# Pair-0 one-hot lookups widened to two batch pairs for the first feature set, with the id spreading, emb bank order and turn order reworked to match

A Trainium2 kernel in raw Bass, reviewed for correctness before it was run.

## The reference

~~~python
import numpy as np
import jax
import jax.numpy as jnp
def _softmax(x, axis=-1):
    return jax.nn.softmax(x, axis=axis)
def _gelu(x):
    return jax.nn.gelu(x, approximate=True)
def _silu(x):
    return jax.nn.silu(x)
def _sigmoid(x):
    return jax.nn.sigmoid(x)
def _layernorm(x, axis=-1, eps=1e-05):
    m = jnp.mean(x, axis=axis, keepdims=True)
    v = jnp.var(x, axis=axis, keepdims=True)
    return (x - m) / jnp.sqrt(v + eps)
def _scatter_add(tgt, idx, src, axis=0):
    return tgt.at[idx].add(src)
def _segment_sum(src, seg, n):
    return jax.ops.segment_sum(src, seg, n)
kernel_name = 'mk_dlrm_tower_d1_rec_r8_f699b3'
def setup_inputs(seed: int=0):
    np.random.seed(seed)
    _w = jnp.asarray
    def _rec_inputs():
        import jax
        import jax.numpy as jnp
        _tk = jax.random.key(seed)
        dense_ctx = jax.random.normal(jax.random.fold_in(_tk, 190), (2048, 16), jnp.float32)
        ids = jnp.stack([jax.random.randint(jax.random.fold_in(_tk, 200 + f), (2048,), 0, v, jnp.int32) for f, v in enumerate([125000, 12500, 12500, 1000, 12500, 1000, 12500, 1000, 1000, 12500, 1250, 1000, 12500, 1000, 1000, 1000, 1250, 12500, 1250, 12500, 12500, 1250, 1000, 1000, 1000, 1000, 1000])], axis=1)
        tbl_0 = 0.05 * jax.random.normal(jax.random.fold_in(_tk, 500 + 0), (125000, 128), jnp.float32)
        tbl_1 = 0.05 * jax.random.normal(jax.random.fold_in(_tk, 500 + 1), (12500, 128), jnp.float32)
        tbl_2 = 0.05 * jax.random.normal(jax.random.fold_in(_tk, 500 + 2), (12500, 128), jnp.float32)
        tbl_3 = 0.05 * jax.random.normal(jax.random.fold_in(_tk, 500 + 3), (1000, 128), jnp.float32)
        tbl_4 = 0.05 * jax.random.normal(jax.random.fold_in(_tk, 500 + 4), (12500, 128), jnp.float32)
        tbl_5 = 0.05 * jax.random.normal(jax.random.fold_in(_tk, 500 + 5), (1000, 128), jnp.float32)
        tbl_6 = 0.05 * jax.random.normal(jax.random.fold_in(_tk, 500 + 6), (12500, 128), jnp.float32)
        tbl_7 = 0.05 * jax.random.normal(jax.random.fold_in(_tk, 500 + 7), (1000, 128), jnp.float32)
        tbl_8 = 0.05 * jax.random.normal(jax.random.fold_in(_tk, 500 + 8), (1000, 128), jnp.float32)
        tbl_9 = 0.05 * jax.random.normal(jax.random.fold_in(_tk, 500 + 9), (12500, 128), jnp.float32)
        tbl_10 = 0.05 * jax.random.normal(jax.random.fold_in(_tk, 500 + 10), (1250, 128), jnp.float32)
        tbl_11 = 0.05 * jax.random.normal(jax.random.fold_in(_tk, 500 + 11), (1000, 128), jnp.float32)
        tbl_12 = 0.05 * jax.random.normal(jax.random.fold_in(_tk, 500 + 12), (12500, 128), jnp.float32)
        tbl_13 = 0.05 * jax.random.normal(jax.random.fold_in(_tk, 500 + 13), (1000, 128), jnp.float32)
        tbl_14 = 0.05 * jax.random.normal(jax.random.fold_in(_tk, 500 + 14), (1000, 128), jnp.float32)
        tbl_15 = 0.05 * jax.random.normal(jax.random.fold_in(_tk, 500 + 15), (1000, 128), jnp.float32)
        tbl_16 = 0.05 * jax.random.normal(jax.random.fold_in(_tk, 500 + 16), (1250, 128), jnp.float32)
        tbl_17 = 0.05 * jax.random.normal(jax.random.fold_in(_tk, 500 + 17), (12500, 128), jnp.float32)
        tbl_18 = 0.05 * jax.random.normal(jax.random.fold_in(_tk, 500 + 18), (1250, 128), jnp.float32)
        tbl_19 = 0.05 * jax.random.normal(jax.random.fold_in(_tk, 500 + 19), (12500, 128), jnp.float32)
        tbl_20 = 0.05 * jax.random.normal(jax.random.fold_in(_tk, 500 + 20), (12500, 128), jnp.float32)
        tbl_21 = 0.05 * jax.random.normal(jax.random.fold_in(_tk, 500 + 21), (1250, 128), jnp.float32)
        tbl_22 = 0.05 * jax.random.normal(jax.random.fold_in(_tk, 500 + 22), (1000, 128), jnp.float32)
        tbl_23 = 0.05 * jax.random.normal(jax.random.fold_in(_tk, 500 + 23), (1000, 128), jnp.float32)
        tbl_24 = 0.05 * jax.random.normal(jax.random.fold_in(_tk, 500 + 24), (1000, 128), jnp.float32)
        tbl_25 = 0.05 * jax.random.normal(jax.random.fold_in(_tk, 500 + 25), (1000, 128), jnp.float32)
        tbl_26 = 0.05 * jax.random.normal(jax.random.fold_in(_tk, 500 + 26), (1000, 128), jnp.float32)
        _rk = jax.random.fold_in(_tk, 7)
        W_top1 = 0.0521996 * jax.random.normal(jax.random.fold_in(_tk, 801), (367, 512), jnp.float32)
        W_top2 = 0.0441942 * jax.random.normal(jax.random.fold_in(_tk, 802), (512, 256), jnp.float32)
        W_top3 = 0.0625 * jax.random.normal(jax.random.fold_in(_tk, 803), (256, 1), jnp.float32)
        b_top1 = jnp.zeros((512,), jnp.float32)
        b_top2 = jnp.zeros((256,), jnp.float32)
        return (dense_ctx, ids, tbl_0, tbl_1, tbl_2, tbl_3, tbl_4, tbl_5, tbl_6, tbl_7, tbl_8, tbl_9, tbl_10, tbl_11, tbl_12, tbl_13, tbl_14, tbl_15, tbl_16, tbl_17, tbl_18, tbl_19, tbl_20, tbl_21, tbl_22, tbl_23, tbl_24, tbl_25, tbl_26, W_top1, b_top1, W_top2, b_top2, W_top3)
    dense_ctx, ids, tbl_0, tbl_1, tbl_2, tbl_3, tbl_4, tbl_5, tbl_6, tbl_7, tbl_8, tbl_9, tbl_10, tbl_11, tbl_12, tbl_13, tbl_14, tbl_15, tbl_16, tbl_17, tbl_18, tbl_19, tbl_20, tbl_21, tbl_22, tbl_23, tbl_24, tbl_25, tbl_26, W_top1, b_top1, W_top2, b_top2, W_top3 = _rec_inputs()
    def _L0_rec_setup():
        import jax, jax.numpy as jnp
        import numpy as np
        NUM_FEATURES = 27
        EMBED_DIM = 128
        BATCH = 4096
        key = jax.random.key(seed)
        inputs = jax.random.normal(key, (BATCH, NUM_FEATURES, EMBED_DIM), dtype=jnp.float32)
        return {'inputs': inputs}
    _L0_rec_all = _L0_rec_setup()
    _L0_rec_in = {k: v for k, v in _L0_rec_all.items() if k in ()}
    del _L0_rec_all
    return {'dense_ctx': dense_ctx, 'ids': ids, 'tbl_0': tbl_0, 'tbl_1': tbl_1, 'tbl_2': tbl_2, 'tbl_3': tbl_3, 'tbl_4': tbl_4, 'tbl_5': tbl_5, 'tbl_6': tbl_6, 'tbl_7': tbl_7, 'tbl_8': tbl_8, 'tbl_9': tbl_9, 'tbl_10': tbl_10, 'tbl_11': tbl_11, 'tbl_12': tbl_12, 'tbl_13': tbl_13, 'tbl_14': tbl_14, 'tbl_15': tbl_15, 'tbl_16': tbl_16, 'tbl_17': tbl_17, 'tbl_18': tbl_18, 'tbl_19': tbl_19, 'tbl_20': tbl_20, 'tbl_21': tbl_21, 'tbl_22': tbl_22, 'tbl_23': tbl_23, 'tbl_24': tbl_24, 'tbl_25': tbl_25, 'tbl_26': tbl_26, 'W_top1': W_top1, 'b_top1': b_top1, 'W_top2': W_top2, 'b_top2': b_top2, 'W_top3': W_top3}
def reference(dense_ctx, ids, tbl_0, tbl_1, tbl_2, tbl_3, tbl_4, tbl_5, tbl_6, tbl_7, tbl_8, tbl_9, tbl_10, tbl_11, tbl_12, tbl_13, tbl_14, tbl_15, tbl_16, tbl_17, tbl_18, tbl_19, tbl_20, tbl_21, tbl_22, tbl_23, tbl_24, tbl_25, tbl_26, W_top1, b_top1, W_top2, b_top2, W_top3):
    import jax
    import jax.numpy as jnp
    def _L0_rec_ref(inputs):
        import jax, jax.numpy as jnp
        import numpy as np
        NUM_FEATURES = 27
        EMBED_DIM = 128
        BATCH = 4096
        interactions = jnp.einsum('bnd,bmd->bnm', inputs, inputs)
        n = inputs.shape[1]
        i, j = jnp.triu_indices(n, k=1)
        return interactions[:, i, j]
    e = jnp.stack([tbl_0[ids[:, 0]], tbl_1[ids[:, 1]], tbl_2[ids[:, 2]], tbl_3[ids[:, 3]], tbl_4[ids[:, 4]], tbl_5[ids[:, 5]], tbl_6[ids[:, 6]], tbl_7[ids[:, 7]], tbl_8[ids[:, 8]], tbl_9[ids[:, 9]], tbl_10[ids[:, 10]], tbl_11[ids[:, 11]], tbl_12[ids[:, 12]], tbl_13[ids[:, 13]], tbl_14[ids[:, 14]], tbl_15[ids[:, 15]], tbl_16[ids[:, 16]], tbl_17[ids[:, 17]], tbl_18[ids[:, 18]], tbl_19[ids[:, 19]], tbl_20[ids[:, 20]], tbl_21[ids[:, 21]], tbl_22[ids[:, 22]], tbl_23[ids[:, 23]], tbl_24[ids[:, 24]], tbl_25[ids[:, 25]], tbl_26[ids[:, 26]]], axis=1)
    z = _L0_rec_ref(e)
    z = z.reshape(z.shape[0], -1)
    h = jnp.concatenate([z, dense_ctx], axis=1)
    h = jnp.maximum(h @ W_top1 + b_top1, 0.0)
    h = jnp.maximum(h @ W_top2 + b_top2, 0.0)
    y = h @ W_top3
    return y
_drawn_inputs = setup_inputs
def setup_inputs(seed=0):
    import zlib
    import numpy as np
    out = dict(_drawn_inputs(seed))
    spreads = {'b_top1': (0.0, 0.1), 'b_top2': (0.0, 0.1)}
    factors = {}
    for name, (base, spread) in spreads.items():
        noise = np.random.default_rng([zlib.crc32(name.encode()), seed]).standard_normal(out[name].shape)
        drawn = base * np.exp(spread * noise) if base else spread * noise
        out[name] = jnp.asarray(drawn.astype(out[name].dtype))
    for name, factor in factors.items():
        out[name] = (out[name] * factor).astype(out[name].dtype)
    return out
~~~

## The kernel before

This version passed the check below.

~~~python
from contextlib import ExitStack
import numpy as np
import concourse.bass as bass
from concourse import mybir
F32 = mybir.dt.float32
F32R = mybir.dt.float32r
I32 = mybir.dt.int32
ALU = mybir.AluOpType
ACT = mybir.ActivationFunctionType
P = 128
BATCH = 2048
NF = 27
DIM = 128
DENSE = 16
HID1, HID2 = 512, 256
M1, M2 = HID1 // P, HID2 // P
TILES = 2
PAIR = TILES * P
PAIRS = BATCH // PAIR
LAST = PAIRS - 1
VOCAB_ONEHOT = 1000
ROWS = 125
ROWS_PER = VOCAB_ONEHOT // ROWS
ONEHOT = [3, 5, 7, 8, 11, 13, 14, 15, 22, 23]
GATHERED = [f for f in range(NF) if f not in ONEHOT]
NG, NO = len(GATHERED), len(ONEHOT)
SLOT_FEATURE = GATHERED + ONEHOT
ONEHOT_RING = 3
SET = NO // 2
LOOKUPS = [(0, 0, 1), (1, 0, 1), (0, 1, 2), (1, 1, 1), (1, 2, 2), (0, 3, 2), (1, 4, 2), (0, 5, 2), (1, 6, 2), (0, 7, 1)]
IDS_PARTS = ((0, 3), (3, SET))
EMB_BANKS = 3
TURNS_A_BANK = 4
TURN_BANKS = -(-NG // TURNS_A_BANK)
def list_lookups():
    out, pieces = [], 0
    for group, p0, pairs in LOOKUPS:
        for k in range(group * SET, (group + 1) * SET):
            out.append((p0, k, p0, pairs, pieces))
            pieces += pairs
    return out
LOOKUP_LIST = list_lookups()
def list_banks():
    out = []
    for p in range(PAIRS):
        looks = [("look", i) for i, lookup in enumerate(LOOKUP_LIST) if lookup[0] == p]
        turns = [[("turn", p * TILES + t, n) for n in range(TURN_BANKS)] for t in range(TILES)]
        cut = len(looks) * 3 // 5
        out += looks[:cut] + turns[0] + looks[cut:] + turns[1]
    return out
BANK_LIST = list_banks()
BANK_INDEX = {bank: i for i, bank in enumerate(BANK_LIST)}
HALVES, ABREAST = 2, 2
QUARTERS = HALVES * ABREAST
GROUPS = P // QUARTERS
GRAM_COLS = ABREAST * NF
HALF_ROWS = P // HALVES
GRAM_PART = HALF_ROWS + GRAM_COLS
GROUPS_A_BANK = 8
GRAM_BANKS = 2
TILE_GRAMS = GROUPS // GROUPS_A_BANK
PAIR_GRAMS = TILES * TILE_GRAMS
RUN = TILES * GROUPS
SHIFTS = 14
FIRSTS = NF - 1
STEP_FIRSTS = (9, 9, 8)
STEPS = len(STEP_FIRSTS)
DENSE_PART = 96
MLP_CHUNKS = M1 + M2 + 1
STAGES = 4
NQ = P
QUAD = 1
DENSE_COLUMN = (STEPS - 1) * P + DENSE_PART
def product_place(first, shift):
    step = min(first // STEP_FIRSTS[0], STEPS - 1)
    place = (shift - 1) * STEP_FIRSTS[step] + first - step * STEP_FIRSTS[0]
    if step == STEPS - 1 and place >= DENSE_PART:
        place += DENSE
    return step, place
def folded_pairs():
    seen, out = set(), []
    for first in range(FIRSTS):
        for shift in range(1, SHIFTS + 1):
            row, other = divmod(first * NF + first + shift, NF)
            pair = frozenset((row, other))
            if pair in seen:
                continue
            seen.add(pair)
            step, place = product_place(first, shift)
            slot = row if place >= row else row - NF
            out.append((step * P + place - slot, slot, other))
    assert len(out) == NF * (NF - 1) // 2
    return out
def build(nc, dense_t, ids_rows, ids_onehot, gathered_tables, onehot_tables, w1, w2, w3, b1, b2, out):
    with ExitStack() as ctx:
        def sb(name, shape, dt=F32):
            return ctx.enter_context(nc.sbuf_tensor(name, shape, dt))
        def sem(name):
            return ctx.enter_context(nc.semaphore(name))
        def bank(name):
            return ctx.enter_context(nc.psum_tensor(name, [P, 512], F32))
        idx = sb("idx", [P, PAIRS, TILES * NG], I32)
        ids_b = sb("ids_b", [P, SET * TILES * PAIR], I32)
        rows = sb("rows", [P, TILES, NG, DIM])
        emb = sb("emb", [P, TILES, P, NF])
        gram = sb("gram", [P, ABREAST, NF, RUN])
        z = sb("z", [P, STEPS, PAIR])
        table_hi = sb("table_hi", [P, NO, ROWS_PER, DIM], F32R)
        table_lo = sb("table_lo", [P, NO, ROWS_PER, DIM], F32R)
        onehot = sb("onehot", [P, ONEHOT_RING, ROWS_PER * PAIR], F32R)
        row_id_i = sb("row_id_i", [P, ROWS_PER], I32)
        ident = sb("ident", [P, P])
        w1_sb = sb("w1_sb", [P, STEPS, HID1])
        w2_sb = sb("w2_sb", [P, M1, HID2])
        w3_sb = sb("w3_sb", [P, M2])
        b1_sb = sb("b1_sb", [P, M1])
        b2_sb = sb("b2_sb", [P, M2])
        dense = sb("dense", [P, 2, PAIR])
        held = sb("held", [P, SET, PAIR])
        h1 = sb("h1", [P, M1, PAIR])
        h2 = sb("h2", [P, M2, PAIR])
        y = sb("y", [1, 2, PAIR])
        products = nc.dram_tensor("products", (2, NF, NF, QUARTERS, RUN), F32)
        last_products = nc.dram_tensor("last_products", (TILES, NF, NF, QUARTERS, GROUPS), F32)
        part = ROWS_PER * DIM
        gram_flat = gram[:, :, :, :].rearrange("p s j g -> p (s j g)")
        stages = [gram_flat[0:ROWS, k * part:(k + 1) * part] for k in range(STAGES - 1)]
        stages.append(h1[0:ROWS, :, :].rearrange("p m b -> p (m b)"))
        first_ids_i = z[0:NO, 0, :].bitcast(I32)
        first_ids = z[0:NO, 1, :]
        emb_ps = [bank(f"emb_ps{i}") for i in range(EMB_BANKS)]
        gram_ps = [bank(f"gram_ps{i}") for i in range(GRAM_BANKS)]
        mlp_ps = [bank(f"mlp_ps{i}") for i in range(2)]
        row_id = bank("row_id")
        spread_ps = [ps[:, c0:c0 + PAIR] for ps in mlp_ps for c0 in (0, PAIR)]
        HALF_TABLE = part // GRAM_BANKS
        idx_loaded = [sem(f"idx_loaded{i}") for i in range(2)]
        ids_first = sem("ids_first")
        ids_first_f = sem("ids_first_f")
        ids_spread = sem("ids_spread")
        ids_loaded = [sem(f"ids_loaded{i}") for i in range(len(IDS_PARTS))]
        table_loaded = [sem(f"table_loaded{i}") for i in range(NO)]
        weights_loaded = sem("weights_loaded")
        dense_loaded = [sem(f"dense_loaded{i}") for i in range(2)]
        dense_placed = sem("dense_placed")
        held_taken = sem("held_taken")
        held_placed = sem("held_placed")
        gathered = [[sem(f"gathered{t}_{i}") for i in range(TURN_BANKS)] for t in range(TILES)]
        ident_steps = sem("ident_steps")
        table_rounded = sem("table_rounded")
        table_shown = sem("table_shown")
        table_split = sem("table_split")
        numbered = sem("numbered")
        onehot_ready = sem("onehot_ready")
        onehot_read = sem("onehot_read")
        turned = sem("turned")
        emb_taken = sem("emb_taken")
        gram_full = sem("gram_full")
        gram_taken = sem("gram_taken")
        products_out = sem("products_out")
        z_loaded = sem("z_loaded")
        last_z_loaded = [sem(f"last_z_loaded{t}") for t in range(TILES)]
        last_products_out = [sem(f"last_products_out{t}") for t in range(TILES)]
        mlp_full = sem("mlp_full")
        mlp_taken = sem("mlp_taken")
        y_stored = [sem(f"y_stored{i}") for i in range(2)]
        Z_LOADS = STEPS + 1
        ROW_PARTS = ((0, 16), (16, NF))
        TABLE_PARTS = ((0, 120), (120, ROWS))
        def turn_bank(n):
            return n * TURNS_A_BANK, min(TURNS_A_BANK, NG - n * TURNS_A_BANK)
        def turns_before(p, t, n=0):
            return (p * TILES + t) * TURN_BANKS + n
        def pieces_by(i):
            return LOOKUP_LIST[i][4] + LOOKUP_LIST[i][3]
        def tile_end(p, t):
            last = BANK_INDEX[("turn", p * TILES + t, TURN_BANKS - 1)]
            looks = [BANK_INDEX[("look", i)] for i, lookup in enumerate(LOOKUP_LIST) if lookup[0] == p]
            return max([last] + looks) + 1
        def ids_place(i):
            _, k, _, pairs, _ = LOOKUP_LIST[i]
            part = 0 if k % SET < IDS_PARTS[0][1] else 1
            first = IDS_PARTS[part][0]
            c0 = first * TILES * PAIR + (k % SET - first) * pairs * PAIR
            return part, c0, c0 + pairs * PAIR
        block = ctx.enter_context(nc.Block())
        @block.sync
        def _(sp):
            def load_ids(n, part):
                group, p0, pairs = LOOKUPS[n]
                k0, k1 = IDS_PARTS[part]
                if n > 2:
                    sp.wait_ge(onehot_ready, pieces_by((n - 1) * SET + k1 - 1))
                c0 = k0 * TILES * PAIR
                width = pairs * PAIR
                sp.dma_start(ids_b[:, c0:c0 + (k1 - k0) * width].rearrange("p (k b) -> p k b", b=width),
                             ids_onehot[group * SET + k0:group * SET + k1, p0 * PAIR:p0 * PAIR + width]
                             .partition_broadcast(P)).then_inc(ids_loaded[part], 16)
            def load_dense(p):
                if p >= 2:
                    sp.wait_ge(dense_placed, p - 1)
                sp.dma_start(dense[DENSE_PART:DENSE_PART + DENSE, p % 2, :], dense_t[:, p * PAIR:(p + 1) * PAIR]
                             ).then_inc(dense_loaded[p % 2], 16)
            def load_table(n):
                if n >= STAGES:
                    sp.wait_ge(table_split, (n - STAGES + 1) * GRAM_BANKS)
                table = onehot_tables[n].rearrange("(p j) d -> p (j d)", j=ROWS_PER)
                for p0, p1 in TABLE_PARTS:
                    sp.dma_start(stages[n % STAGES][p0:p1, :], table[p0:p1, :]).then_inc(table_loaded[n], 16)
            def store_products(p):
                sp.wait_ge(gram_taken, (p + 1) * PAIR_GRAMS)
                for q in range(QUARTERS):
                    half, s = divmod(q, ABREAST)
                    row = half * HALF_ROWS + s * NF
                    sp.dma_start(products[p % 2, :, :, q, :], gram[row:row + NF, s, :, :]).then_inc(products_out, 16)
            def entries(p, step, shift0, shift1):
                first = step * STEP_FIRSTS[0]
                offset = (p % 2) * NF * NF * PAIR + (first * (NF + 1) + shift0) * PAIR
                return bass.AP(products, offset, [[PAIR, shift1 - shift0], [(NF + 1) * PAIR, STEP_FIRSTS[step]],
                                                  [1, PAIR]])
            def store_tile(t):
                sp.wait_ge(gram_taken, LAST * PAIR_GRAMS + (t + 1) * TILE_GRAMS)
                for q in range(QUARTERS):
                    half, s = divmod(q, ABREAST)
                    row = half * HALF_ROWS + s * NF
                    for f0, f1 in ROW_PARTS:
                        sp.dma_start(last_products[t, f0:f1, :, q, :],
                                     gram[row + f0:row + f1, s, :, t * GROUPS:(t + 1) * GROUPS]
                                     ).then_inc(last_products_out[t], 16)
            def tile_entries(t, step, shift0, shift1):
                first = step * STEP_FIRSTS[0]
                offset = t * NF * NF * P + (first * (NF + 1) + shift0) * P
                return bass.AP(last_products, offset, [[P, shift1 - shift0], [(NF + 1) * P, STEP_FIRSTS[step]], [1, P]])
            def load_tile_z(t):
                sp.wait_ge(mlp_full, (LAST - 1) * MLP_CHUNKS + M1)
                sp.wait_ge(last_products_out[t], QUARTERS * len(ROW_PARTS) * 16)
                c0 = t * P
                for step in range(STEPS - 1):
                    n = STEP_FIRSTS[step] * SHIFTS
                    sp.dma_start(z[0:n, step, c0:c0 + P], tile_entries(t, step, 1, SHIFTS + 1)
                                 ).then_inc(last_z_loaded[t], 16)
                split = 1 + DENSE_PART // STEP_FIRSTS[-1]
                sp.dma_start(z[0:DENSE_PART, STEPS - 1, c0:c0 + P], tile_entries(t, STEPS - 1, 1, split)
                             ).then_inc(last_z_loaded[t], 16)
                sp.dma_start(z[DENSE_PART + DENSE:P, STEPS - 1, c0:c0 + P],
                             tile_entries(t, STEPS - 1, split, SHIFTS + 1)).then_inc(last_z_loaded[t], 16)
            def load_z(p):
                if p > 0:
                    sp.wait_ge(mlp_full, (p - 1) * MLP_CHUNKS + M1)
                sp.wait_ge(products_out, (p + 1) * QUARTERS * 16)
                for step in range(STEPS - 1):
                    n = STEP_FIRSTS[step] * SHIFTS
                    sp.dma_start(z[0:n, step, :], entries(p, step, 1, SHIFTS + 1)).then_inc(z_loaded, 16)
                split = 1 + DENSE_PART // STEP_FIRSTS[-1]
                sp.dma_start(z[0:DENSE_PART, STEPS - 1, :], entries(p, STEPS - 1, 1, split)).then_inc(z_loaded, 16)
                sp.dma_start(z[DENSE_PART + DENSE:P, STEPS - 1, :],
                             entries(p, STEPS - 1, split, SHIFTS + 1)).then_inc(z_loaded, 16)
            def store_y(p):
                sp.wait_ge(mlp_taken, (p + (2 if p == LAST else 1)) * MLP_CHUNKS)
                sp.dma_start(out[p * PAIR:(p + 1) * PAIR, :].rearrange("n o -> o n"), y[:, p % 2, :]
                             ).then_inc(y_stored[p % 2], 16)
            sp.dma_start(idx[:, 0, :], ids_rows[0, :, :]).then_inc(idx_loaded[0], 16)
            sp.dma_start(first_ids_i, ids_onehot[:, 0:PAIR]).then_inc(ids_first, 16)
            for n in range(NO):
                load_table(n)
            sp.dma_start(idx[:, 1:PAIRS, :], ids_rows[1:PAIRS, :, :].rearrange("a p f -> p a f")
                         ).then_inc(idx_loaded[1], 16)
            for dst, src in ((w1_sb, w1), (w2_sb, w2), (w3_sb, w3), (b1_sb, b1), (b2_sb, b2)):
                sp.dma_start(dst[:], src).then_inc(weights_loaded, 16)
            load_dense(0)
            load_dense(1)
            for part in range(len(IDS_PARTS)):
                load_ids(2, part)
            for p in range(PAIRS):
                if p > 0:
                    store_products(p - 1)
                    load_z(p - 1)
                    if p + 1 < PAIRS:
                        load_dense(p + 1)
                for n, lookup in enumerate(LOOKUPS):
                    if n > 2 and LOOKUPS[n - 1][1] == p:
                        for part in range(len(IDS_PARTS)):
                            load_ids(n, part)
                if 0 < p < PAIRS - 1:
                    store_y(p - 1)
            store_tile(0)
            load_tile_z(0)
            store_y(LAST - 1)
            store_tile(1)
            load_tile_z(1)
            store_y(LAST)
            for par in range(2):
                sp.wait_ge(y_stored[par], 16 * (PAIRS // 2))
        @block.gpsimd
        def _(pool):
            nc.gpsimd.memset(ident[:], 0.0).then_inc(ident_steps, 1)
            nc.gpsimd.iota(row_id_i[:], pattern=[[1, ROWS_PER]], base=0,
                           channel_multiplier=ROWS_PER).then_inc(ident_steps, 1)
            pool.wait_ge(ident_steps, 2)
            nc.gpsimd.affine_select(out=ident[:], in_=ident[:], compare_op=ALU.not_equal, fill=1.0,
                                    base=0, pattern=[[-1, P]], channel_multiplier=1).then_inc(ident_steps, 1)
            for p in range(PAIRS):
                if p < 2:
                    pool.wait_ge(idx_loaded[p], 16)
                for t in range(TILES):
                    for n in range(TURN_BANKS):
                        if p > 0:
                            pool.wait_ge(turned, turns_before(p - 1, t, n + 1))
                        first, size = turn_bank(n)
                        for f in range(first, first + size):
                            col = t * NG + f
                            pool.indirect_dma_start(
                                out=rows[:, t, f, :], out_offset=None, in_=gathered_tables[f],
                                in_offset=bass.IndirectOffsetOnAxis(ap=idx[:, p, col:col + 1], axis=0),
                            ).then_inc(gathered[t][n], 16)
        @block.tensor
        def _(pe):
            def free_emb_bank(bank):
                b = BANK_INDEX[bank]
                if b >= EMB_BANKS:
                    pe.wait_ge(emb_taken, b - EMB_BANKS + 1)
                return emb_ps[b % EMB_BANKS]
            def look_up(i):
                _, k, p0, pairs, piece = LOOKUP_LIST[i]
                ps = free_emb_bank(("look", i))
                if i < NO:
                    pe.wait_ge(table_split, (k + 1) * GRAM_BANKS)
                chunks = ROWS_PER // pairs
                width = pairs * PAIR
                for part in range(pairs):
                    pe.wait_ge(onehot_ready, piece + part + 1)
                    columns = onehot[0:ROWS, (piece + part) % ONEHOT_RING, :].rearrange("p (j b) -> p j b", b=width)
                    for c in range(chunks):
                        j = part * chunks + c
                        nc.tensor.matmul(ps[:, 0:width], table_hi[0:ROWS, k, j, :], columns[:, c, :],
                                         start=j == 0, stop=False)
                        last = nc.tensor.matmul(ps[:, 0:width], table_lo[0:ROWS, k, j, :], columns[:, c, :],
                                                start=False, stop=j == ROWS_PER - 1)
                    last.then_inc(onehot_read, 1)
            def turn(p, t):
                for n in range(TURN_BANKS):
                    ps = free_emb_bank(("turn", p * TILES + t, n))
                    first, size = turn_bank(n)
                    pe.wait_ge(gathered[t][n], (p + 1) * 16 * size)
                    for f in range(size):
                        last = nc.tensor.transpose(ps[:, f * P:(f + 1) * P], rows[:, t, first + f, :], ident[:])
                    last.then_inc(turned, 1)
            def gram_products(p, t):
                pe.wait_ge(emb_taken, tile_end(p, t))
                for i in range(TILE_GRAMS):
                    a = p * PAIR_GRAMS + t * TILE_GRAMS + i
                    if a >= GRAM_BANKS:
                        pe.wait_ge(gram_taken, a - GRAM_BANKS + 1)
                    ps = gram_ps[a % GRAM_BANKS]
                    for b in range(GROUPS_A_BANK):
                        group = i * GROUPS_A_BANK + b
                        for half in range(HALVES):
                            first = group * QUARTERS + half * ABREAST
                            samples = emb[:, t, first:first + ABREAST, :].rearrange("d s f -> d (s f)")
                            last = nc.tensor.matmul(
                                ps[half * HALF_ROWS:half * HALF_ROWS + GRAM_COLS, b * GRAM_COLS:(b + 1) * GRAM_COLS],
                                samples, samples, start=True, stop=True)
                    last.then_inc(gram_full, 1)
            def free_mlp_bank(chunk):
                if chunk >= 2:
                    pe.wait_ge(mlp_taken, chunk - 1)
                return mlp_ps[chunk % 2]
            def layer1(p, chunk, c0, c1):
                pe.wait_ge(dense_placed, p + 1)
                for m in range(M1):
                    ps = free_mlp_bank(chunk + m)
                    for s in range(STEPS):
                        k = P if s == STEPS - 1 else STEP_FIRSTS[s] * SHIFTS
                        last = nc.tensor.matmul(ps[:, 0:c1 - c0], w1_sb[0:k, s, m * P:(m + 1) * P], z[0:k, s, c0:c1],
                                                start=s == 0, stop=s == STEPS - 1)
                    last.then_inc(mlp_full, 1)
            def layer2(chunk, c0, c1):
                pe.wait_ge(mlp_taken, chunk + M1)
                for m in range(M2):
                    ps = free_mlp_bank(chunk + M1 + m)
                    for k in range(M1):
                        last = nc.tensor.matmul(ps[:, 0:c1 - c0], w2_sb[:, k, m * P:(m + 1) * P], h1[:, k, c0:c1],
                                                start=k == 0, stop=k == M1 - 1)
                    last.then_inc(mlp_full, 1)
            def layer3(chunk, c0, c1):
                pe.wait_ge(mlp_taken, chunk + M1 + M2)
                ps = free_mlp_bank(chunk + M1 + M2)
                for k in range(M2):
                    last = nc.tensor.matmul(ps[0:1, 0:c1 - c0], w3_sb[:, k:k + 1], h2[:, k, c0:c1],
                                            start=k == 0, stop=k == M2 - 1)
                last.then_inc(mlp_full, 1)
            def spread_ids(k):
                nc.tensor.matmul(spread_ps[k % len(spread_ps)][0:ROWS, :],
                                 ident[0:NO, k:k + 1].broadcast_to([NO, ROWS]), first_ids,
                                 start=True, stop=True).then_inc(ids_spread, 1)
            pe.wait_ge(ident_steps, 3)
            pe.wait_ge(ids_first_f, 1)
            for k in range(len(spread_ps)):
                spread_ids(k)
            for p in range(PAIRS):
                looks = [i for i, lookup in enumerate(LOOKUP_LIST) if lookup[0] == p]
                for i in looks:
                    if i == looks[len(looks) * 3 // 5]:
                        turn(p, 0)
                    look_up(i)
                    if i % 2 == 1 and i + len(spread_ps) <= NO + 1:
                        for k in range(i + 3, min(i + 5, NO)):
                            spread_ids(k)
                if p == LAST:
                    gram_products(p, 0)
                if p > 0:
                    if p == 1:
                        pe.wait_ge(weights_loaded, 5 * 16)
                    chunk = (p - 1) * MLP_CHUNKS
                    pe.wait_ge(z_loaded, p * Z_LOADS * 16)
                    layer1(p - 1, chunk, 0, PAIR)
                if p < LAST:
                    turn(p, 1)
                if p > 0:
                    layer2(chunk, 0, PAIR)
                if p < LAST:
                    gram_products(p, 0)
                if p > 0:
                    layer3(chunk, 0, PAIR)
                if p == LAST:
                    turn(p, 1)
                gram_products(p, 1)
            for t in range(TILES):
                chunk = (LAST + t) * MLP_CHUNKS
                pe.wait_ge(last_z_loaded[t], Z_LOADS * 16)
                layer1(LAST, chunk, t * P, (t + 1) * P)
                layer2(chunk, t * P, (t + 1) * P)
                layer3(chunk, t * P, (t + 1) * P)
        @block.vector
        def _(dve):
            def make_onehot(i, part):
                _, k, p0, pairs, piece = LOOKUP_LIST[i]
                width = pairs * PAIR
                chunks = ROWS_PER // pairs
                if i < NO:
                    dve.wait_ge(ids_spread, k // 2 * 2 + 2)
                    ids, row = spread_ps[k % len(spread_ps)][0:ROWS, :], row_id_i
                else:
                    loaded, c0, c1 = ids_place(i)
                    dve.wait_ge(ids_loaded[loaded], (i // SET - 1) * 16)
                    ids, row = ids_b[0:ROWS, c0:c1], row_id
                seq = piece + part
                if seq >= ONEHOT_RING:
                    dve.wait_ge(onehot_read, seq - ONEHOT_RING + 1)
                operands = [ids.unsqueeze(1).broadcast_to([ROWS, chunks, width]),
                            row[0:ROWS, part * chunks:(part + 1) * chunks].unsqueeze(2).broadcast_to(
                                [ROWS, chunks, width])]
                if i < NO:
                    operands.reverse()
                nc.vector.tensor_tensor(
                    onehot[0:ROWS, seq % ONEHOT_RING, :].rearrange("p (j b) -> p j b", b=width),
                    *operands, ALU.is_equal).then_inc(onehot_ready, 1)
            dve.wait_ge(ids_first, 16)
            nc.vector.tensor_copy(first_ids, first_ids_i).then_inc(ids_first_f, 1)
            dve.wait_ge(ident_steps, 2)
            nc.vector.tensor_copy(row_id[:, 0:ROWS_PER], row_id_i[:]).then_inc(numbered, 1)
            dve.wait_ge(numbered, 1)
            for n in range(NO):
                make_onehot(n, 0)
                dve.wait_ge(table_loaded[n], 16 * len(TABLE_PARTS))
                for i in range(GRAM_BANKS):
                    dve.wait_ge(table_shown, n * GRAM_BANKS + i + 1)
                    c0 = i * HALF_TABLE
                    nc.vector.tensor_tensor(
                        table_lo[0:ROWS, n, :, :].rearrange("p j d -> p (j d)")[:, c0:c0 + HALF_TABLE],
                        stages[n % STAGES][:, c0:c0 + HALF_TABLE], gram_ps[i][0:ROWS, 0:HALF_TABLE],
                        ALU.subtract).then_inc(table_split, 1)
            for i in range(NO, len(LOOKUP_LIST)):
                for part in range(LOOKUP_LIST[i][3]):
                    make_onehot(i, part)
        @block.scalar
        def _(act):
            def round_table(n):
                act.wait_ge(table_loaded[n], 16 * len(TABLE_PARTS))
                rounded = table_hi[0:ROWS, n, :, :].rearrange("p j d -> p (j d)")
                nc.scalar.copy(rounded, stages[n % STAGES]).then_inc(table_rounded, 1)
            def show_table(n):
                rounded = table_hi[0:ROWS, n, :, :].rearrange("p j d -> p (j d)")
                act.wait_ge(table_rounded, n + 1)
                for i in range(GRAM_BANKS):
                    if n > 0:
                        act.wait_ge(table_split, (n - 1) * GRAM_BANKS + i + 1)
                    c0 = i * HALF_TABLE
                    nc.scalar.copy(gram_ps[i][0:ROWS, 0:HALF_TABLE], rounded[:, c0:c0 + HALF_TABLE].bitcast(F32)
                                   ).then_inc(table_shown, 1)
            def take_lookup(i):
                _, k, _, pairs, _ = LOOKUP_LIST[i]
                act.wait_ge(onehot_read, pieces_by(i))
                ps = emb_ps[BANK_INDEX[("look", i)] % EMB_BANKS]
                if pairs == 2:
                    nc.scalar.copy(held[:, k % SET, :], ps[:, PAIR:2 * PAIR]).then_inc(held_taken, 1)
                nc.scalar.copy(emb[:, :, :, NG + k], ps[:, 0:PAIR].rearrange("d (t b) -> d t b", t=TILES)
                               ).then_inc(emb_taken, 1)
            def place_held(p):
                for n, (group, p0, pairs) in enumerate(LOOKUPS):
                    if p0 == p - 1 and pairs == 2:
                        act.wait_ge(held_taken, sum(pairs - 1 for _, _, pairs in LOOKUPS[:n + 1]) * SET)
                        slot = NG + group * SET
                        nc.scalar.copy(emb[:, :, :, slot:slot + SET].rearrange("d t b f -> d (t b) f"),
                                       held[:, :, :].rearrange("d f b -> d b f")).then_inc(held_placed, 1)
                        act.wait_ge(held_placed, sum(pairs - 1 for _, _, pairs in LOOKUPS[:n + 1]))
            def take_turned(p, t):
                for n in range(TURN_BANKS):
                    act.wait_ge(turned, turns_before(p, t, n + 1))
                    first, size = turn_bank(n)
                    ps = emb_ps[BANK_INDEX[("turn", p * TILES + t, n)] % EMB_BANKS]
                    nc.scalar.copy(emb[:, t, :, first:first + size],
                                   ps[:, 0:size * P].rearrange("d (f b) -> d b f", f=size)).then_inc(emb_taken, 1)
            def take_gram(p, t):
                if t == 0 and p > 0:
                    act.wait_ge(products_out, p * QUARTERS * 16)
                for i in range(TILE_GRAMS):
                    a = p * PAIR_GRAMS + t * TILE_GRAMS + i
                    act.wait_ge(gram_full, a + 1)
                    g0 = t * GROUPS + i * GROUPS_A_BANK
                    nc.scalar.copy(
                        gram[0:GRAM_PART, :, :, g0:g0 + GROUPS_A_BANK].rearrange("r s j g -> r (s j) g"),
                        gram_ps[a % GRAM_BANKS][0:GRAM_PART, 0:GROUPS_A_BANK * GRAM_COLS].rearrange(
                            "r (g c) -> r c g", c=GRAM_COLS)).then_inc(gram_taken, 1)
            def take_layer1(chunk, c0, c1):
                for m in range(M1):
                    act.wait_ge(mlp_full, chunk + m + 1)
                    nc.scalar.activation(h1[:, m, c0:c1], mlp_ps[(chunk + m) % 2][:, 0:c1 - c0], ACT.Relu,
                                         bias=b1_sb[:, m:m + 1]).then_inc(mlp_taken, 1)
            def take_layer2(chunk, c0, c1):
                for m in range(M2):
                    act.wait_ge(mlp_full, chunk + M1 + m + 1)
                    nc.scalar.activation(h2[:, m, c0:c1], mlp_ps[(chunk + M1 + m) % 2][:, 0:c1 - c0], ACT.Relu,
                                         bias=b2_sb[:, m:m + 1]).then_inc(mlp_taken, 1)
            def take_layer3(p, chunk, c0, c1):
                act.wait_ge(mlp_full, chunk + MLP_CHUNKS)
                if p >= 2:
                    act.wait_ge(y_stored[p % 2], p // 2 * 16)
                nc.scalar.copy(y[:, p % 2, c0:c1].rearrange("o (g q) -> o q g", q=QUARTERS),
                               mlp_ps[(chunk + M1 + M2) % 2][0:1, 0:c1 - c0].rearrange("o (q g) -> o q g", q=QUARTERS)
                               ).then_inc(mlp_taken, 1)
            def place_dense(p):
                act.wait_ge(dense_loaded[p % 2], (p // 2 + 1) * 16)
                spans = [(0, PAIR)] if p < LAST else [(t * P, (t + 1) * P) for t in range(TILES)]
                for c0, c1 in spans:
                    last = nc.scalar.copy(
                        z[DENSE_PART:DENSE_PART + DENSE, STEPS - 1, c0:c1].rearrange("d (q g) -> d q g", q=QUARTERS),
                        dense[DENSE_PART:DENSE_PART + DENSE, p % 2, c0:c1].rearrange("d (g q) -> d q g", q=QUARTERS))
                last.then_inc(dense_placed, 1)
            ahead = EMB_BANKS + 1
            for n in range(ahead):
                round_table(n)
                if n < 2:
                    show_table(n)
            for p in range(PAIRS):
                place_held(p)
                looks = [i for i, lookup in enumerate(LOOKUP_LIST) if lookup[0] == p]
                for i in looks:
                    if i == looks[len(looks) * 3 // 5]:
                        take_turned(p, 0)
                    take_lookup(i)
                    if i + 2 < NO:
                        show_table(i + 2)
                    if i + ahead < NO:
                        round_table(i + ahead)
                if p == LAST:
                    take_gram(p, 0)
                chunk = (p - 1) * MLP_CHUNKS
                if p > 0:
                    take_layer1(chunk, 0, PAIR)
                place_dense(p)
                if p < LAST:
                    take_turned(p, 1)
                if p > 0:
                    take_layer2(chunk, 0, PAIR)
                if p == 0:
                    act.wait_ge(table_split, NO * GRAM_BANKS)
                if p < LAST:
                    take_gram(p, 0)
                if p > 0:
                    take_layer3(p - 1, chunk, 0, PAIR)
                if p == LAST:
                    take_turned(p, 1)
                take_gram(p, 1)
            for t in range(TILES):
                chunk = (LAST + t) * MLP_CHUNKS
                take_layer1(chunk, t * P, (t + 1) * P)
                take_layer2(chunk, t * P, (t + 1) * P)
                take_layer3(LAST, chunk, t * P, (t + 1) * P)
def layer1_layout(w):
    laid = np.zeros((STEPS, P, HID1), w.dtype)
    for c, row, other in folded_pairs():
        i, j = sorted((SLOT_FEATURE[row], SLOT_FEATURE[other]))
        n = i * NF - i * (i + 1) // 2 + (j - i - 1)
        laid[c // NQ, (c % NQ) * QUAD + row] = w[n]
    q = DENSE_COLUMN % NQ
    laid[DENSE_COLUMN // NQ, q * QUAD:q * QUAD + DENSE] = w[NF * (NF - 1) // 2:]
    return laid.transpose(1, 0, 2)
def kernel(**inputs):
    import concourse.bacc as bacc
    from concourse.bass_utils import run_bass_kernel_spmd
    a = {k: np.asarray(v) for k, v in inputs.items()}
    ids = a["ids"]
    nc = bacc.Bacc("TRN2", target_bir_lowering=False, num_devices=1)
    arrays = {}
    def dram(name, array):
        arrays[name] = np.ascontiguousarray(array)
        return nc.dram_tensor(name, arrays[name].shape, mybir.dt.from_np(arrays[name].dtype),
                              kind="ExternalInput").ap()
    out = nc.dram_tensor("out", (BATCH, 1), F32, kind="ExternalOutput").ap()
    build(
        nc,
        dram("dense_t", a["dense_ctx"].T),
        dram("ids_rows", ids[:, GATHERED].reshape(PAIRS, TILES, P, NG).transpose(0, 2, 1, 3)
             .reshape(PAIRS, P, TILES * NG)),
        dram("ids_onehot", ids[:, ONEHOT].T),
        [dram(f"tbl_{f}_rows", a[f"tbl_{f}"]) for f in GATHERED],
        [dram(f"tbl_{f}_rows", a[f"tbl_{f}"]) for f in ONEHOT],
        dram("w1", layer1_layout(a["W_top1"])),
        dram("w2", a["W_top2"].reshape(M1, P, HID2).transpose(1, 0, 2)),
        dram("w3", a["W_top3"].reshape(M2, P).T),
        dram("b1", a["b_top1"].reshape(M1, P).T),
        dram("b2", a["b_top2"].reshape(M2, P).T),
        out,
    )
    r = run_bass_kernel_spmd(nc, [arrays], core_ids=[0])
    return r.results[0]["out"]
~~~

## The change

The first set of one-hot features now looks up pairs 0 and 1 together, so pair 1 has five lookups left instead of ten and one fewer ids reload is needed. The first ids are loaded 512 columns wide into `h2`, converted into `z`, and spread one feature per `mlp_ps` bank. The second half of each double one-hot is built after that feature's table split. Pair 0's second tile of turns moves ahead of its last lookup, so the tensor engine works on gathered rows while the last table is prepared.

~~~diff
--- before.py
+++ after.py
@@ -26,9 +26,9 @@
 NG, NO = len(GATHERED), len(ONEHOT)
 SLOT_FEATURE = GATHERED + ONEHOT
 ONEHOT_RING = 3
 SET = NO // 2
-LOOKUPS = [(0, 0, 1), (1, 0, 1), (0, 1, 2), (1, 1, 1), (1, 2, 2), (0, 3, 2), (1, 4, 2), (0, 5, 2), (1, 6, 2), (0, 7, 1)]
+LOOKUPS = [(0, 0, 2), (1, 0, 1), (1, 1, 2), (0, 2, 2), (1, 3, 2), (0, 4, 2), (1, 5, 2), (0, 6, 2), (1, 7, 1)]
 IDS_PARTS = ((0, 3), (3, SET))
 EMB_BANKS = 3
 TURNS_A_BANK = 4
 TURN_BANKS = -(-NG // TURNS_A_BANK)
@@ -45,9 +45,10 @@
     for p in range(PAIRS):
         looks = [("look", i) for i, lookup in enumerate(LOOKUP_LIST) if lookup[0] == p]
         turns = [[("turn", p * TILES + t, n) for n in range(TURN_BANKS)] for t in range(TILES)]
         cut = len(looks) * 3 // 5
-        out += looks[:cut] + turns[0] + looks[cut:] + turns[1]
+        end = len(looks) - 1 if p == 0 else len(looks)
+        out += looks[:cut] + turns[0] + looks[cut:end] + turns[1] + looks[end:]
     return out
 BANK_LIST = list_banks()
 BANK_INDEX = {bank: i for i, bank in enumerate(BANK_LIST)}
 HALVES, ABREAST = 2, 2
@@ -125,15 +126,15 @@
         part = ROWS_PER * DIM
         gram_flat = gram[:, :, :, :].rearrange("p s j g -> p (s j g)")
         stages = [gram_flat[0:ROWS, k * part:(k + 1) * part] for k in range(STAGES - 1)]
         stages.append(h1[0:ROWS, :, :].rearrange("p m b -> p (m b)"))
-        first_ids_i = z[0:NO, 0, :].bitcast(I32)
-        first_ids = z[0:NO, 1, :]
+        first_ids_i = h2[0:NO, :, :].rearrange("k p b -> k (p b)").bitcast(I32)
+        first_ids = z[0:NO, 0:2, :].rearrange("k p b -> k (p b)")
         emb_ps = [bank(f"emb_ps{i}") for i in range(EMB_BANKS)]
         gram_ps = [bank(f"gram_ps{i}") for i in range(GRAM_BANKS)]
         mlp_ps = [bank(f"mlp_ps{i}") for i in range(2)]
         row_id = bank("row_id")
-        spread_ps = [ps[:, c0:c0 + PAIR] for ps in mlp_ps for c0 in (0, PAIR)]
+        spread_ps = mlp_ps
         HALF_TABLE = part // GRAM_BANKS
         idx_loaded = [sem(f"idx_loaded{i}") for i in range(2)]
         ids_first = sem("ids_first")
         ids_first_f = sem("ids_first_f")
@@ -259,9 +260,9 @@
                 sp.wait_ge(mlp_taken, (p + (2 if p == LAST else 1)) * MLP_CHUNKS)
                 sp.dma_start(out[p * PAIR:(p + 1) * PAIR, :].rearrange("n o -> o n"), y[:, p % 2, :]
                              ).then_inc(y_stored[p % 2], 16)
             sp.dma_start(idx[:, 0, :], ids_rows[0, :, :]).then_inc(idx_loaded[0], 16)
-            sp.dma_start(first_ids_i, ids_onehot[:, 0:PAIR]).then_inc(ids_first, 16)
+            sp.dma_start(first_ids_i, ids_onehot[:, 0:2 * PAIR]).then_inc(ids_first, 16)
             for n in range(NO):
                 load_table(n)
             sp.dma_start(idx[:, 1:PAIRS, :], ids_rows[1:PAIRS, :, :].rearrange("a p f -> p a f")
                          ).then_inc(idx_loaded[1], 16)
@@ -389,10 +390,11 @@
                     last = nc.tensor.matmul(ps[0:1, 0:c1 - c0], w3_sb[:, k:k + 1], h2[:, k, c0:c1],
                                             start=k == 0, stop=k == M2 - 1)
                 last.then_inc(mlp_full, 1)
             def spread_ids(k):
-                nc.tensor.matmul(spread_ps[k % len(spread_ps)][0:ROWS, :],
-                                 ident[0:NO, k:k + 1].broadcast_to([NO, ROWS]), first_ids,
+                width = LOOKUP_LIST[k][3] * PAIR
+                nc.tensor.matmul(spread_ps[k % len(spread_ps)][0:ROWS, 0:width],
+                                 ident[0:NO, k:k + 1].broadcast_to([NO, ROWS]), first_ids[:, 0:width],
                                  start=True, stop=True).then_inc(ids_spread, 1)
             pe.wait_ge(ident_steps, 3)
             pe.wait_ge(ids_first_f, 1)
             for k in range(len(spread_ps)):
@@ -401,21 +403,22 @@
                 looks = [i for i, lookup in enumerate(LOOKUP_LIST) if lookup[0] == p]
                 for i in looks:
                     if i == looks[len(looks) * 3 // 5]:
                         turn(p, 0)
+                    if p == 0 and i == looks[-1]:
+                        turn(p, 1)
                     look_up(i)
-                    if i % 2 == 1 and i + len(spread_ps) <= NO + 1:
-                        for k in range(i + 3, min(i + 5, NO)):
-                            spread_ids(k)
+                    if i + len(spread_ps) < NO:
+                        spread_ids(i + len(spread_ps))
                 if p == LAST:
                     gram_products(p, 0)
                 if p > 0:
                     if p == 1:
                         pe.wait_ge(weights_loaded, 5 * 16)
                     chunk = (p - 1) * MLP_CHUNKS
                     pe.wait_ge(z_loaded, p * Z_LOADS * 16)
                     layer1(p - 1, chunk, 0, PAIR)
-                if p < LAST:
+                if 0 < p < LAST:
                     turn(p, 1)
                 if p > 0:
                     layer2(chunk, 0, PAIR)
                 if p < LAST:
@@ -437,10 +440,10 @@
                 _, k, p0, pairs, piece = LOOKUP_LIST[i]
                 width = pairs * PAIR
                 chunks = ROWS_PER // pairs
                 if i < NO:
-                    dve.wait_ge(ids_spread, k // 2 * 2 + 2)
-                    ids, row = spread_ps[k % len(spread_ps)][0:ROWS, :], row_id_i
+                    dve.wait_ge(ids_spread, k + 1)
+                    ids, row = spread_ps[k % len(spread_ps)][0:ROWS, 0:width], row_id_i
                 else:
                     loaded, c0, c1 = ids_place(i)
                     dve.wait_ge(ids_loaded[loaded], (i // SET - 1) * 16)
                     ids, row = ids_b[0:ROWS, c0:c1], row_id
@@ -469,8 +472,10 @@
                     nc.vector.tensor_tensor(
                         table_lo[0:ROWS, n, :, :].rearrange("p j d -> p (j d)")[:, c0:c0 + HALF_TABLE],
                         stages[n % STAGES][:, c0:c0 + HALF_TABLE], gram_ps[i][0:ROWS, 0:HALF_TABLE],
                         ALU.subtract).then_inc(table_split, 1)
+                for part in range(1, LOOKUP_LIST[n][3]):
+                    make_onehot(n, part)
             for i in range(NO, len(LOOKUP_LIST)):
                 for part in range(LOOKUP_LIST[i][3]):
                     make_onehot(i, part)
         @block.scalar
@@ -557,8 +562,10 @@
                 looks = [i for i, lookup in enumerate(LOOKUP_LIST) if lookup[0] == p]
                 for i in looks:
                     if i == looks[len(looks) * 3 // 5]:
                         take_turned(p, 0)
+                    if p == 0 and i == looks[-1]:
+                        take_turned(p, 1)
                     take_lookup(i)
                     if i + 2 < NO:
                         show_table(i + 2)
                     if i + ahead < NO:
@@ -568,9 +575,9 @@
                 chunk = (p - 1) * MLP_CHUNKS
                 if p > 0:
                     take_layer1(chunk, 0, PAIR)
                 place_dense(p)
-                if p < LAST:
+                if 0 < p < LAST:
                     take_turned(p, 1)
                 if p > 0:
                     take_layer2(chunk, 0, PAIR)
                 if p == 0:
~~~

## The check

The check is the build for the chip, then a run in the instruction-level simulator with its race detector on. The run must end, and the outputs must be finite and agree with the reference within bounds. The ways it can end:

A. it passes
B. a data race: two accesses to the same memory (SBUF, PSUM or DRAM) that nothing orders, a PSUM bank conflict among them
C. a semaphore race: a wait that different increments can meet, or an increment or clear that is not ordered with a wait and can change what the wait sees
D. deadlock or hang: instructions wait on each other for ever, whether the build finds the cycle, the simulator stops, or the run times out
E. NaN or inf turns up in an output or on the way
F. wrong values: finite, but they differ from the reference by more than the check allows
G. a read of memory that was never written or still holds another tile's data, or an access out of bounds
H. the build refuses the kernel: no space, an operand or instruction that the hardware rules do not allow, or a check of the builder such as low-precision accumulation
I. the chip stops the program with an error

## The review, before the run

**Schedule tables.** Group 0 now covers pairs 0-1, 2-3, 4-5, 6-7; group 1 covers 0, 1-2, 3-4, 5-6, 7. Every pair is covered once. `LOOKUP_LIST` has 45 entries and 80 pieces. Entries 0..9 still have `i == k`, so `LOOKUP_LIST[k][3]` in `spread_ids` is the right width: 512 for k 0..4, 256 for k 5..9.

**Emb bank order.** For pair 0, `list_banks` gives looks 0-5, five turns, looks 6-8, five turns, look 9. PE has `if p == 0 and i == looks[-1]: turn(p, 1)` before `look_up(i)`, and ACT mirrors it with `take_turned`. Both later `turn`/`take_turned` calls are limited to `0 < p < LAST`, so nothing is issued twice. `tile_end(0, t)` is 20, exactly pair 0's `emb_taken` count.

**Spread banks (least trusted).** `spread_ps = mlp_ps` leaves two slots. PE writes `spread_ids(i + 2)` into bank `i % 2` after `look_up(i)`. That lookup has waited `onehot_ready >= piece + part + 1` for each of its parts, so both DVE reads of the bank are finished. DVE waits `ids_spread >= k + 1`. PE fills one bank while DVE reads the other, so there is no bank conflict. Layer 1 of pair 0 reuses the banks after look 9 has waited for `onehot_ready` 15. A 512-column fp32 output fills one bank exactly.

**One-hot ring.** DVE builds `(n, 0)`, splits table n, then builds `(n, 1)`, so increments stay in piece order. Piece 3 waits `onehot_read >= 1`, which is look 0 part 0. That needs only `table_split >= 2` and piece 0, both already done. Piece 4 needs look 0 part 1, and piece 1 is built by then. Piece 9 needs look 3 part 0, with split 3 done.

**ACT/DVE/SP cycle in pair 0.** `show_table(n)` follows `take_lookup(n-2)`, which needs the pieces and split of n-2; DVE has finished both before split n. `round_table(8)`, after look 4, needs table 8, whose load waits for `table_split` 10; split 4 needs `show_table(4)`, issued after look 2. `round_table(9)` needs split 5, shown after look 3. Look 9 needs split 9, shown after look 7, before `take_turned(0, 1)`. No cycle found.

**Held rows.** Pairs 0..6 each hold exactly one double lookup. `place_held(1)` waits `held_taken` 5, then 10, 15 and so on; `held_placed` counts 1, 2, 3. Writes to `held` come after the `held_placed` wait. `place_held(p)` overwrites `emb` after `take_gram(p-1, 1)` has waited for that pair's last gram product.

**Staging in `h2` and `z`.** The DMA fills `h2[0:10]` with 512 int32 columns, and DVE reads it after `ids_first`. ACT first writes `h2` after `mlp_full`, which follows PE's `ids_first_f` wait. `z[0:10, 0:2, :]` is fully written before PE reads it. `load_z(0)` comes behind `products_out`, hence `gram_taken`, `gram_full` and every spread matmul. `place_dense(0)` touches only step 2, partitions 96..111.

**Ids ring.** Loads n = 2..8 make seven increments per part; the largest wait is `(8 - 1) * 16`. Load n waits on the last reader of n-1 through `pieces_by((n - 1) * SET + k1 - 1)`. SP issues load n in pair n-2, ahead of its use in pair n-1.

**Gram overlay.** PE's gram writes wait for `emb_taken` 20, hence `table_split` 20. ACT's explicit `table_split` wait still stands before it overwrites the stages in `gram`.

**Shapes and numerics.** Two-pair pieces are 4 × 512, filling the 2048-column slot. Part 1 uses row ids 4..7, matching `j = part * chunks + c`. Ids below 1000 times an identity are exact in fp32. Each DVE compare has one PSUM input. Columns 0:256 go to `emb` and 256:512 to `held`, matching natural id order.

A 0.93, B 0.02, C 0.01, D 0.015, E 0.003, F 0.01, G 0.004, H 0.006, I 0.002

Forecast: A

## The result

The version passed the check. It also gave the right result on a Trainium2 chip.

## An earlier try

An earlier version of this change read memory that it had not written, or went out of bounds:

~~~text
RuntimeError: Attempt to read data for sbuf tensor onehot (id: 14) accessed memory that's uninitialized
~~~

From that version to this one:

~~~diff
--- before.py
+++ after.py
@@ -473,6 +473,8 @@
                         table_lo[0:ROWS, n, :, :].rearrange("p j d -> p (j d)")[:, c0:c0 + HALF_TABLE],
                         stages[n % STAGES][:, c0:c0 + HALF_TABLE], gram_ps[i][0:ROWS, 0:HALF_TABLE],
                         ALU.subtract).then_inc(table_split, 1)
+                for part in range(1, LOOKUP_LIST[n][3]):
+                    make_onehot(n, part)
             for i in range(NO, len(LOOKUP_LIST)):
                 for part in range(LOOKUP_LIST[i][3]):
                     make_onehot(i, part)
~~~

## Which parts matter

Each of these was run through the same check:

- the change without its part at lines 30 to 49 (from `LOOKUPS = [(0, 0, 1), (1, 0, 1), (0, 1, 2), (1, 1, 1), (1, 2, 2), (0, `) of the kernel before: read memory that it had not written, or went out of bounds ("RuntimeError: Attempt to read data for sbuf tensor emb (id: 9) accessed memory that's partially uninitialized")
- the change without its part at lines 263 to 394 (from `sp.dma_start(first_ids_i, ids_onehot[:, 0:PAIR]).then_inc(ids_first, 1`) of the kernel before: was refused by the build ("AssertionError: in_.size() = 2560, out.size() = 5120 in_.shape = (10, 256), out.shape = (10, 512) /   line 617, in kernel: build( /   line 188, in build: @block.sync")
- the change without its part at lines 441 to 473 (from `dve.wait_ge(ids_spread, k // 2 * 2 + 2)`) of the kernel before: was refused by the build ("AssertionError: Failed to broadcast [[512, 125], [1, 1], [1, 512]] to [125, 8, 256] /   line 616, in kernel: build( /   line 437, in build: @block.vector")

## Why

**One-hot pieces keep their order.** `onehot_ready` is a plain count, so the tensor engine takes "count reached `piece + part + 1`" to mean that piece has been written. Entries 0 to 4 now own two pieces each and entries 5 to 9 own one, 15 in all. The vector engine must therefore write (0,0), (0,1), (1,0), (1,1) and so on. The lines that secure this are `for part in range(1, LOOKUP_LIST[n][3]):` and `make_onehot(n, part)`, placed after the split of table n and before the next `make_onehot(n, 0)`.

The earlier try lacked exactly those two lines. There the second build was (1,0), which is piece 2: it wrote ring slot 2 and raised the count to 2. Lookup 0, part 1 waited for 2 and read slot 1, which nothing had written. The message names `onehot` as uninitialized. The count was high enough, but it had been earned by another piece.

**The bank list matches the issue order.** PE and ACT run pair 0 as looks 0-5, five turns, looks 6-8, five turns, look 9. `out += looks[:cut] + turns[0] + looks[cut:end] + turns[1] + looks[end:]` gives the same order, so look 9 has index 19. `tile_end(0, t)` is then 20, and `pe.wait_ge(emb_taken, tile_end(p, t))` holds the gram products until look 9 has been copied into `emb`.

The run without lines 30 to 49 restored the old lookups and the old bank list, under the new issue order. Look 9 then had index 14 and `tile_end(0, 0)` was 15. After looks 0-5, five turns, looks 6-8 and one turn of the second tile, `emb_taken` is already 15, while look 9's column is still missing. This accounts for `emb` being "partially uninitialized". By the code the old indices also put look 9 (14) and a second-tile turn (17) in the same bank, with look 9 itself waiting only for 12; but the last second-tile turn (19), issued before look 9, has already waited for `emb_taken` 17, which is turn 17's copy, so the bank is free by then.

**Two spread slots are enough.** `spread_ids(i + len(spread_ps))` refills bank `i % 2` after `look_up(i)`. That lookup waits `onehot_ready` for each of its parts, so the vector engine's reads of the bank have finished. The other direction is `dve.wait_ge(ids_spread, k + 1)`. Refilling before `look_up(i)` would have lost the first order; not run.

**No cycle through the ring.** Piece 4, for example, waits `onehot_read` 2, which needs pieces 0 and 1 and split 0. All three come earlier in the vector engine's own order. Building both parts before the split would have left part 1 still in time for its lookup; the effect on schedule is not run.

**Widths.** The run without lines 263 to 394 was refused on `in_.size() = 2560, out.size() = 5120`: the load was 256 columns wide and the staging 512. The run without lines 441 to 473 was refused on broadcasting 512 columns to `[125, 8, 256]`, the shape of a single-pair lookup; k = 5 is the first of these. Both show that the slices belong together, and neither reached the simulator.

**What stays open.** No run isolates the `k + 1` wait, the two-slot refill, the staging in `h2` and `z`, or the moved turn on one engine only. These rest on reading and on the complete version passing. No timing is shown.

## On a chip

The version also gave the right result on a Trainium2 chip, so for this kernel a chip run backs the simulator pass. One good result does not cover every relative timing of the engines. The Trainium skill's page "PSUM — Partial Sum Buffer" says two engines in one bank and quadrant at once raise an error, and in the two spread banks the `onehot_ready` and `ids_spread` waits in the code keep the tensor and vector engines apart.

## The review in hindsight

The forecast was right. Two of its steps match runs shown above.

"DVE builds `(n, 0)`, splits table n, then builds `(n, 1)`, so increments stay in piece order" names the property whose absence broke the earlier try.

"`tile_end(0, t)` is 20, exactly pair 0's `emb_taken` count" is the number that falls to 15 for the first tile under the old list, as the run with `emb` partially uninitialized bears out.

The place the review trusted least, the spread banks, is one that no run isolates. Its argument there, that `look_up(i)` has waited for every part before the bank is refilled, follows from the code.

## What to carry to other kernels

When one trip of a producer loop grows from one item to several, check that items are produced in the numbering the consumer's counted wait assumes. A count that is reached by a later item can let the consumer read a slot nobody wrote, as the earlier try showed. When instructions are reordered on several engines, recompute every index and end count derived from a separate order table: here a stale table released the gram products before the last lookup was copied.
